# A change to a kernel

A Trainium2 kernel in raw Bass. Each change is traced through the code before it is run; then its result is given, and at the end why.

## The inputs

The reference program's inputs, by name, type and shape:

~~~text
x: float32 [6250, 512]
src: int32 [106250]
dst: int32 [106250]
L0_gnn_Wq: float32 [512, 512]
L0_gnn_bq: float32 [512]
L0_gnn_Wv: float32 [512, 512]
L0_gnn_bv: float32 [512]
L0_gnn_Wg: float32 [512, 512]
L0_gnn_bg: float32 [512]
L0_gnn_gamma: float32 [512]
L0_gnn_beta: float32 [512]
~~~

## The kernel

This version passes the check below. Parts that the changes do not touch are left out, as marked.

~~~python
from contextlib import ExitStack
import numpy as np
import concourse.bass as bass
from concourse import mybir
F32 = mybir.dt.float32
F32R = mybir.dt.float32r
F16 = mybir.dt.float16
BF16 = mybir.dt.bfloat16
I32 = mybir.dt.int32
U32 = mybir.dt.uint32
U16 = mybir.dt.uint16
ALU = mybir.AluOpType
ACT = mybir.ActivationFunctionType
AX = mybir.AxisListType
P = 128
LEAD = 18
BIG = 4096.0
UP = 1024.0
PAIR = 520
# ... lines 20 to 25 left out
def done(n):
    return n + (1 + LEAD)
def freed(n, depth):
    return n + (1 + LEAD - depth)
def build_layer(nc, x, src, dst, Wq, bq, Wv, bv, Wg, bg, gamma, beta, out):
    N, D = x.shape
    E = src.shape[0]
    B = D // P
    TILES = -(-N // P)
# ... lines 35 to 38 left out
    GROUP, STAIRS = 9, 4
# ... lines 40 to 43 left out
    RING = 9
    HOT = 6
    PAIRS = 4
# ... lines 47 to 52 left out
    FUSED = 12
    QV_TILES = TILES - FUSED
# ... lines 55 to 72 left out
    with ctx:
        def sb(name, shape, dt):
            return ctx.enter_context(nc.sbuf_tensor(name, shape, dt))
# ... lines 76 to 82 left out
        pairs = sb("pairs", [P, PAIRS, PAIR], F32)
# ... lines 84 to 86 left out
        stage = sb("stage", [P, 6, D], F32)
        combine = sb("combine", [P, D], F32)
        bias = sb("bias", [P, 2, D], F32)
        extra_row = sb("extra_row", [P, PAIR], F32)
# ... lines 91 to 99 left out
        squares_out = sb("squares_out", [P, D], BF16)[:, :]
# ... lines 101 to 106 left out
        ident_h = sb("ident_h", [P, P], F16)
        row_v_square = sb("row_v_square", [P, TILES], F32)
        cos_sin_v = sb("cos_sin_v", [P, 2 * TILES], F32)
        dinv = sb("dinv", [P, TILES], F32)
        cos_sin = sb("cos_sin", [P, 2 * TILES], F32)
        row_sum = sb("row_sum", [P, TILES], F32)
        schedule = sb("schedule", [1, 3 * TILES], I32)
        stats = sb("stats", [P, 6, 8], F32)
        moment_sums = sb("moment_sums", [P, 8], F32)
        sums = sb("sums", [P, B, 4], F32R)
        cs = sb("cs", [P, TILES, 4], F16)
        both_parts = sb("both_parts", [4, 2], F32)
        bn_parts = sb("bn_parts", [P, 3, 6], F32)
        small = sb("small", [P, 16], F32)
        first_node = sb("first_node", [P, TILES], F32)
        ones = sb("ones", [1, P], F32)
        banks = [bank(f"bank{n}") for n in range(8)]
        gcn_banks = banks[0:2]
        edge_banks = banks[6], banks[7], banks[0], banks[6]
        sum_rows = stage[0:4, 2, :]
# ... lines 127 to 136 left out
        bias_raw = nodes[:, 12 * D:13 * D]
        neg = nodes[:, 40 * D:40 * D + COLS]
        degrees = nodes[:, 42 * D:42 * D + P]
        late = 44 * D
        dst_f = nodes[:, late:late + COLS]
        dst_mod = nodes[:, late + COLS:late + 2 * COLS]
        misc = nodes[:, late + 2 * COLS:late + 2 * COLS + 600]
        undo = nodes[:, late + 2 * COLS + 600:late + 2 * COLS + 600 + P]
# ... lines 145 to 168 left out
        def halves(row):
            return row[:, 0:D // 2].bitcast(F16), row[:, D // 2:D].bitcast(F16)
# ... lines 171 to 174 left out
        def squares_until(t):
            if t < HIST_TILES:
                return min(t + 1, EARLY_SQUARES)
            return min(t + 1, EARLY_SQUARES + 3 * (t - HIST_TILES + 1))
# ... lines 179 to 184 left out
        def tile_of(ap, t, w=D):
# ... lines 186 to 195 left out
        def column(ap, c):
            return ap[:, c:c + 1] if isinstance(c, int) else ap[:, bass.ds(c, 1)]
        s = {}
        for name in (
            "setup_done", "pads_set", "dst_loaded", "src_loaded", "bias_loaded", "g_x_turned",
            "pair_hi", "pair_split", "factors_ready", "squared", "dst_placed", "own_added", "own_linked", "own_loaded", "combined_stored",
            "combine_loaded", "m_split", "v_kept", "q_biased", "rows_bias_loaded",
            "moment_split", "o_turned", "consts_set", "columns_ready", "undo_ready", "stairs_ready", "bias_summed", "degrees_flat", "degrees_turned", "chunk_indexed", "extra_indexed", "extra_staged",
# ... lines 204 to 210 stand in the diff
            "ranges_turned", "schedule_ready", "dst_staged", "bins_used", "bins_ready", "g_x_split",
            "degrees_summed", "dinv_ready", "chunk_hot",
            "extra_ready", "gcn_summed", "v_summed", "spread_step", "extremes_turned",
            "factor_spread", "cs_split", "o_split", "o_normed", "o_root1", "o_stats2",
            "o_root2", "variance_linked", "factors_linked", "norm_linked", "mix_linked",
# ... lines 216 to 223 left out
        pair_stored = [sem(f"pair_stored{n}") for n in range(PAIRS)]
# ... lines 225 to 233 left out
        def surplus_of(eng, seq):
            return eng.value_load(column(schedule, seq + 2 * TILES), min_val=0, max_val=CHUNKS - 1)
        def surplus_range(eng, seq):
            return (eng.value_load(column(schedule, seq), min_val=0, max_val=CHUNKS - 1),
                    eng.value_load(column(schedule, seq + TILES), min_val=PER_TILE, max_val=CHUNKS - 1 + PER_TILE))
        def chunk_number(seq, k):
            return seq * PER_TILE + k
        def nth(t):
            return (t + FUSED) % TILES
        def q_tile(t):
            return tile_of(nodes, nth(t))
# ... lines 245 to 249 left out
            return SIN_AT + 3 * t
        def out_at(n):
# ... lines 252 to 258 stand in the diff
            return operands_f16[:, g % 4, 0:D], operands_f16[:, g % 4, D:2 * D]
        def m_values(g):
# ... lines 261 to 269 stand in the diff
            return t // QV_RING + (v_slot(t) > 0) * (FUSED // 2) if t < QV_TILES else nth(t) // 2
        def in_flight(begin, tiles, q):
# ... lines 272 to 275 left out
        def _(sp):
# ... lines 277 to 290 left out
            def g_load(t):
# ... lines 292 to 294 left out
                else:
                    sp.wait_ge(s["g_x_turned"], freed(t, 2 if t < WIDE + 2 else 4))
                sp.dma_start(stage[0:r, n, :], dram_rows(x, t, r)).then_inc(g_x_loaded[n], 16)
# ... lines 298 to 306 left out
            sp.dma_start(bias[:, 0, :], row(bq)).then_inc(s["bias_loaded"], 16)
            sp.dma_start(bias[:, 1, :], row(bv)).then_inc(s["bias_loaded"], 16)
# ... lines 309 to 315 left out
            def table_store(t):
                sp.wait_ge(s["pair_split"], t + 1)
                sp.dma_start(dram_rows(table, t, P), pairs[:, t % PAIRS, :]).then_inc(pair_stored[t % PAIRS], 16)
            def x_load(t, j):
                sp.wait_ge(s["q_summed"], done(nth(FULL - QV_RING + j)) if t < QV_RING else freed(nth(t), QV_RING))
                both = plain(operands[:, :, :]).rearrange("p (l n) d -> p l n d", l=2)[:, :, 1 + j, :]
                sp.dma_start(both, xt_view(t)).then_inc(x_loaded[j], 16)
            for t in range(0, TILES):
# ... lines 324 to 329 left out
                if t < QV_TILES:
# ... lines 331 to 333 left out
            for n in range(4):
                sp.wait_ge(xt_stored[n], 16 * len(range(n, QV_TILES, 4)))
# ... lines 336 to 339 left out
            for n in range(PAIRS):
                sp.wait_ge(pair_stored[n], 16 * len(range(n, TILES, PAIRS)))
            def own_load(seq):
                sp.wait_ge(s["own_added"], freed(seq, 1))
# ... lines 344 to 350 stand in the diff
                sp.wait_ge(s["m_split"], freed(g, 4))
                sp.dma_start(m_values(g), dram_rows(values, g % TILES, P)).then_inc(mv_loaded[g % 4], 16)
            def combined_load(n):
                sp.wait_ge(o_stored[n % 4], n // 4 * 16)
                sp.wait_ge(s["combined_stored"], n * 16 + 16)
                sp.dma_start(stage[:, 2 + n % 4, :], dram_rows(combined, n, P)).then_inc(oc_loaded[n % 4], 16)
            def out_x_load(n, r):
                sp.wait_ge(s["o_stats2"], freed(n, 2))
                sp.dma_start(stage[0:r, n % 2, :], dram_rows(x, n, r)).then_inc(ox_loaded[n % 2], 16)
            for q in range(-HEAD, STEPS):
# ... lines 361 to 363 left out
                if q >= 0 and k == 10:
                    sp.wait_ge(v_stored[v_slot(seq)], 16 * (v_stores_before(seq) + 1))
                    combine_load(seq)
                for t, at in in_flight(qv_at, QV_TILES, q):
                    if at == 4 and t + QV_RING < QV_TILES:
                        x_load(t + QV_RING, t % QV_RING)
                if q == ANGLES:
                    for t in (FULL - 1, FULL, QV_TILES - 3, QV_TILES - 2, QV_TILES - 1):
                        sp.wait_ge(v_stored[v_slot(t)], 16 * (v_stores_before(t) + 1))
                    sp.wait_ge(s["v_kept"], done(TILES - 1))
                    sp.wait_ge(s["q_biased"], done(TILES - 1))
                    sp.dma_start(bias[:, 1, :], row(bg)).then_inc(s["rows_bias_loaded"], 16)
                    sp.dma_start(bias[:, 0, :], row(gamma)).then_inc(s["rows_bias_loaded"], 16)
# ... lines 377 to 384 left out
                if q == OUT_AT:
                    sp.wait_ge(s["moment_split"], 8)
                    sp.dma_start(bias[:, 1, :], row(beta)).then_inc(s["rows_bias_loaded"], 16)
# ... lines 388 to 395 left out
        def _(pool):
# ... lines 397 to 413 left out
            pool.sem_inc(s["chunk_indexed"], LEAD)
            pool.sem_inc(s["extra_indexed"], LEAD)
            pool.sem_inc(s["extra_staged"], LEAD)
# ... lines 417 to 427 left out
            for n in range(PAIRS):
                pool.wait_ge(pair_stored[n], 16 * len(range(n, TILES, PAIRS)))
            extras_done = pool.alloc_register("pool_extras")
            pool.reg_mov(extras_done, 0)
            def lay_out(seq):
                first = pool.value_load(column(schedule, seq), min_val=0, max_val=CHUNKS - 1)
# ... lines 434 to 443 left out
            def gather_tile(seq, surplus):
# ... lines 445 to 447 left out
                for k in range(PER_TILE):
                    if k == LAY_OUT and seq + 1 < TILES:
                        following = lay_out(seq + 1)
                    if chunk_number(seq, k) >= RING:
                        pool.wait_ge(s["chunk_summed"], freed(chunk_number(seq, k), RING))
                    pool.indirect_dma_start(
# ... lines 454 to 461 stand in the diff
                        had = pool.snap(extras_done)
                        wait_apart(pool, s["extra_summed"], had + LEAD)
                        pool.tensor_copy(extra_dst[:, :], column(dst_cols, c)).then_inc(s["extra_staged"], 1)
                        wait_apart(pool, s["extra_staged"], had + (1 + LEAD))
                        pool.tensor_scalar(extra_dst[:, :], extra_dst[:, :], float(seq * P), None, ALU.subtract)
                        pool.tensor_copy(extra_index[:, :], column(src_cols, c))\
                            .then_inc(s["extra_indexed"], 1)
                        wait_apart(pool, s["extra_indexed"], had + (1 + LEAD))
                        pool.indirect_dma_start(
                            out=extra_row[:, :], out_offset=None, in_=table,
# ... lines 472 to 476 left out
            for seq in range(0, TILES):
                surplus = gather_tile(seq, surplus)
# ... lines 479 to 486 stand in the diff
            act.dma_start(raws[0], Wg.rearrange("(k p) n -> p k n", p=P)).then_inc(s["g_raw_loaded"], 16)
            round_weight(0, "g_raw_loaded", g_hi)
            def g_step(t, n, r):
# ... lines 490 to 492 left out
                act.wait_ge(s["g_summed"], freed(t, 4))
                if t - 4 < QV_TILES:
                    act.wait_ge(xt_stored[t % 4], t // 4 * 16)
                else:
                    act.wait_ge(s["q_summed"], done(nth(t - 4)))
                act.copy(x_hi, turned).then_inc(s["g_x_hi"], 1)
# ... lines 499 to 509 stand in the diff
                act.wait_ge(s["factors_ready"], factors_for(n))
                act.wait_ge(pair_stored[n % PAIRS], n // PAIRS * 16)
                act.activation(halves(pairs[:, n % PAIRS, :])[0], tile_of(nodes, n), ACT.Copy,
                               scale=column(row_factor, n)).then_inc(s["pair_hi"], 1)
            def stairs(b):
                act.wait_ge(s["bins_used"], freed(b, 2))
                for n in range(STAIRS):
                    last = act.activation(mod_hot[b % 2][:, HOTS + n, :], iota_bf[:, :], ACT.Sign,
                                          bias=column(stair_edge, b * STAIRS + n))
                last.then_inc(s["stairs_ready"], 1)
# ... lines 520 to 531 stand in the diff
                act.activation(q, q, ACT.Relu).then_inc(s["q_rect"], 1)
            def q_root(t):
                st = stats[:, nth(t) % 3, :]
                act.wait_ge(s["q_stats"], done(nth(t)))
                act.activation(st[:, 2:3], st[:, 1:2], ACT.Sqrt, bias=ln_eps).then_inc(s["q_root"], 1)
# ... lines 537 to 551 stand in the diff
                if QV_TILES <= u - 3 < TILES:
                    q_normalise(u - 3)
            g_step(0, 0, P)
            g_step(1, 1, P)
            for t in range(0, TILES):
# ... lines 557 to 576 left out
                if t == 40:
                    act.wait_ge(s["limits_ready"], 1)
                if t == 47:
# ... lines 580 to 586 stand in the diff
            for n in range(pairs_until(TILES - 1), TILES):
                pair_hi(n)
            for u in (TILES, TILES + 1, TILES + 2):
                beside_g(u)
            def store_combined(seq):
                act.wait_ge(s["gcn_combined"], done(seq))
                act.dma_start(dram_rows(combined, seq, P), combine[:, 0:D]).then_inc(s["combined_stored"], 16)
            def m_round(g):
                v_hi, _ = m_parts(g)
                act.wait_ge(s["m_summed"], freed(g, 4))
                act.wait_ge(mv_loaded[g % 4], g // 4 * 16 + 16)
                act.activation(v_hi, m_values(g), ACT.Copy, scale=column(cos_sin_v, g % TILES * 2 + g // TILES))\
                    .then_inc(s["m_hi"], 1)
            def moments_hi(sweep):
                for b in range(B):
                    act.wait_ge(s["moment_ready"], 4 * sweep + b + 1)
                    act.activation(weights[:, 2 * sweep, b, :], stage[:, 2 + b, :], ACT.Copy, scale=moment_down)\
                        .then_inc(s["moment_hi"], 1)
            def o_round(n, slot):
                act.wait_ge(s["o_turned"], done(n))
                act.wait_ge(s["o_products"], freed(n, 2))
                act.copy(operands[:, 2 * slot, :], turned_banks[slot][:, :]).then_inc(s["o_hi"], 1)
            def o_root(n, j, which):
                st = stats[:, j, :]
                act.wait_ge(s[f"o_stats{which}"], done(n))
                act.activation(operands[:, 5 + n % 2, :], stage[:, 2 + j, :], ACT.Square, bias=st[:, 1:2],
                               accum_out=st[:, 2:3]).then_inc(s[f"o_squared{which}"], 1)
                act.wait_ge(s[f"o_squared{which}"], n + 1)
                act.activation(st[:, 2:3], st[:, 2:3], ACT.Sqrt, bias=ln_eps, scale=1.0 / D)\
                    .then_inc(s[f"o_root{which}"], 1)
            def o_last(n, j, r):
                z = stage[0:r, 2 + j, :]
                act.wait_ge(s["o_final"], done(n))
                act.activation(z, z, ACT.Identity, scale=stats[0:r, j, 3:4], bias=stats[0:r, j, 4:5])\
                    .then_inc(s["o_scaled2"], 1)
                act.wait_ge(s["o_scaled2"], done(n))
                act.dma_start(dram_rows(out, n, r), z).then_inc(o_stored[j], 16)
            for q in range(-HEAD, STEPS + DRAIN):
                seq, k = q // PER_TILE, q % PER_TILE
                if 0 < q < STEPS and seq > 0 and k == 6:
                    store_combined(seq - 1)
# ... lines 628 to 640 stand in the diff
                    act.wait_ge(s["cos_sin_ready"], 1)
                    act.activation(cs[:, :, 0:2], cos_sin[:, :].rearrange("p (t c) -> p t c", c=2), ACT.Copy, scale=UP)\
                        .then_inc(s["cs_rounded"], 1)
# ... lines 644 to 667 left out
        def _(dve):
            def linked(name, item, count):
# ... lines 670 to 675 left out
                    else:
                        dve.wait_ge(s[name], item * count + step[0])
# ... lines 678 to 686 stand in the diff
            dve.memset(ones[:, :], 1.0).then_inc(s["ident_ready"], 1)
            dve.memset(row_sum[:, :], 0.0)
            dve.wait_ge(s["consts_set"], 3)
            dve.tensor_copy(ident_h[:, :], ident[:, :]).then_inc(s["ident_ready"], 1)
# ... lines 691 to 693 left out
            dve.tensor_tensor(g_lo, raws[0], plain(g_hi), ALU.subtract).then_inc(s["raw_split"], 1)
# ... lines 695 to 712 left out
            across = lambda ap: ap.unsqueeze(1).to_broadcast(wide)
            down = lambda ap: ap.unsqueeze(2).to_broadcast(wide)
            def factors(a, b):
                square, scale, factor = row_square[:, a:b], row_scale[:, a:b], row_factor[:, a:b]
                dve.wait_ge(s["squared"], b)
# ... lines 718 to 725 left out
            def pair_split(n):
                pair = pairs[:, n % PAIRS, :]
                hi, lo = halves(pair)
                dve.wait_ge(s["pair_hi"], n + 1)
                dve.scalar_tensor_tensor(lo, tile_of(nodes, n), column(row_factor, n), hi, ALU.mult, ALU.subtract)
                dve.tensor_copy(scale_of(pair), column(row_scale, n)).then_inc(s["pair_split"], 1)
            def between_tiles(t):
# ... lines 733 to 737 left out
                if t == 1:
                    dve.wait_ge(s["bias_loaded"], 48)
                    dve.tensor_tensor(bias[:, 1, :], bias[:, 1, :], bias_raw, ALU.add).then_inc(s["bias_summed"], 1)
                if 3 <= t < 3 + 4 * B and t % 2:
                    n, b = 1 + (t - 3) // (2 * B), (t - 3) // 2 % B
                    dve.wait_ge(s["raw_rounded"], n + 1)
                    dve.tensor_tensor(weights[:, 2 * n - 1, b, :], raws[n][:, b, :], plain(weights[:, 2 * n - 2, b, :]),
                                      ALU.subtract).then_inc(s["raw_split"], 1)
# ... lines 746 to 792 left out
                if t == 41:
                    link(dve.tensor_tensor(col[0:TILES, 1:2], col[0:TILES, 1:2], col[0:TILES, 2:3], ALU.max))
                    dve.tensor_tensor(col[0:TILES, 3:4], col[0:TILES, 1:2], col[0:TILES, 2:3], ALU.subtract)                        .then_inc(s["ranges_ready"], 1)
# ... lines 796 to 798 left out
                if t == 45:
                    dve.wait_ge(s["schedule_ready"], 1)
                    dve.sem_inc(s["setup_done"], 1)
            def bins(b):
                c0, half = b * GROUP, b % 2
                dve.wait_ge(s["bins_used"], freed(b, 2))
                dve.tensor_tensor(div_hot[half][:, :, 0:TILES],
                                  iota_bf[:, 0:TILES].unsqueeze(1).to_broadcast([P, GROUP, TILES]),
                                  dst_div[:, c0:c0 + GROUP].unsqueeze(2).to_broadcast([P, GROUP, TILES]), ALU.is_equal)
                for c in range(HOTS):
                    last = dve.tensor_scalar(mod_hot[half][:, c, :], iota_bf[:, :], column(dst_mod, c0 + c), None,
                                             ALU.is_equal)
                last.then_inc(s["bins_ready"], 1)
            def g_split(t, n, r):
# ... lines 813 to 815 left out
                dve.wait_ge(s["g_x_hi"], done(t))
                dve.tensor_tensor(x_lo, turned, plain(x_hi), ALU.subtract).then_inc(s["g_x_split"], 1)
# ... lines 818 to 824 stand in the diff
            def q_bias(t):
                dve.wait_ge(s["q_summed"], done(nth(t)))
                dve.tensor_tensor(q_tile(t), banks[5 + t % QV_RING if t < QV_TILES else 0][:, :], bias[:, 0, :],
                                  ALU.add).then_inc(s["q_biased"], 1)
            def q_variance(t):
                j = nth(t) % 3
                link = linked("variance_linked", nth(t), 1)
                dve.wait_ge(s["q_rect"], done(nth(t)))
                link(dve.bn_stats(bn_parts[:, j, :], q_tile(t)))
                dve.bn_aggr(stats[:, j, 0:2], bn_parts[:, j, :]).then_inc(s["q_stats"], 1)
            def q_factors(t):
                st = stats[:, nth(t) % 3, :]
                link = linked("factors_linked", nth(t), 1)
                dve.wait_ge(s["q_root"], done(nth(t)))
                link(dve.reciprocal(st[:, 3:4], st[:, 2:3]))
                dve.scalar_tensor_tensor(st[:, 4:5], st[:, 0:1], -1.0, st[:, 3:4],
                                         ALU.mult, ALU.mult).then_inc(s["q_scaled"], 1)
            def q_pair(t):
# ... lines 843 to 859 stand in the diff
                if t < HIST_TILES:
                    bins(3 * t)
# ... lines 862 to 872 left out
                if group[2] == TILES:
                    factors(*group[0:2])
# ... lines 875 to 881 stand in the diff
                dve.wait_ge(s["dst_staged"], seq + 1)
                dve.tensor_scalar(dst_in_tile[:, at:at + PER_TILE], dst_slots[:, at:at + PER_TILE], float(seq * P), None,
                                  ALU.subtract).then_inc(s["dst_placed"], 1)
            def chunk(seq, k):
# ... lines 886 to 894 left out
                dve.wait_ge(s["chunk_summed"], freed(n, HOT))
                dve.tensor_scalar(one_hot[:, k % HOT, :], iota_bf[:, :],
                                  column(dst_in_tile, seq % 2 * PER_TILE + k), scale_of(row), ALU.is_equal, ALU.mult)\
                    .then_inc(s["chunk_hot"], 1)
            def add_own(seq):
# ... lines 900 to 902 left out
                hi, lo = halves(own_rows)
                link(dve.scalar_tensor_tensor(combine[:, :], hi, column(own_scale, seq), combine[:, :],
                                              ALU.mult, ALU.add))
                dve.scalar_tensor_tensor(combine[:, :], lo, column(own_scale, seq), combine[:, :],
                                         ALU.mult, ALU.add).then_inc(s["own_added"], 1)
            def extra_chunks(seq, surplus):
                with dve.If(surplus > 0):
                    with dve.Fori(0, surplus):
                        had = dve.snap(extras_done)
                        dve.wait_ge(s["extra_summed"], had + LEAD)
                        dve.wait_ge(s["extra_landed"], had * 16 + 16)
                        dve.tensor_scalar(extra_hot[:, :], iota_bf[:, :], extra_dst[:, 0:1],
                                          scale_of(extra_row), ALU.is_equal, ALU.mult).then_inc(s["extra_ready"], 1)
# ... lines 916 to 924 left out
            def spread_extremes():
                dve.wait_ge(s["q_kept"], done(TILES - 1))
                dve.wait_ge(s["v_squared"], done(TILES - 1))
# ... lines 928 to 946 left out
            def reduce_angles():
# ... lines 948 to 959 left out
                dve.tensor_scalar(pair[:, :, 0], turns, -1.0, HALF_PI, ALU.mult, ALU.add).then_inc(s["angle_ready"], 1)
# ... lines 961 to 966 left out
            def m_split(g):
                v_hi, v_lo = m_parts(g)
                dve.wait_ge(s["m_hi"], done(g))
                dve.scalar_tensor_tensor(v_lo, m_values(g), column(cos_sin_v, g % TILES * 2 + g // TILES), v_hi,
                                         ALU.mult, ALU.subtract).then_inc(s["m_split"], 1)
            def moments(sweep):
                dve.wait_ge(s["m_summed"], done(sweep * TILES + FULL))
# ... lines 974 to 984 left out
                for b in range(B):
                    at = 2 * b + sweep
                    dve.scalar_tensor_tensor(stage[:, 2 + b, :], bias[:, 1, :], moment_sums[:, at:at + 1],
                                             banks[3 + b][:, :], ALU.mult, ALU.add).then_inc(s["moment_ready"], 1)
# ... lines 989 to 993 left out
            def o_split(n, slot):
                dve.wait_ge(s["o_hi"], done(n))
                dve.tensor_tensor(operands[:, 2 * slot + 1, :], turned_banks[slot][:, :],
                                  plain(operands[:, 2 * slot, :]), ALU.subtract).then_inc(s["o_split"], 1)
            def o_norm(n, slot):
                st = stats[:, 4 + slot, :]
# ... lines 1000 to 1007 left out
                dve.tensor_scalar(st[:, 4:6], pair, st[:, 7:8], None, ALU.mult).then_inc(s["o_norm_ready"], 1)
# ... lines 1009 to 1011 left out
            def o_mix(n, j):
                z, slot = stage[:, 2 + j, :], n % 2
                link = linked("mix_linked", n, 2)
                dve.wait_ge(s["o_products"], done(n))
                dve.wait_ge(s["o_norm_ready"], done(n))
# ... lines 1017 to 1026 left out
            def o_affine(n, j):
                z, st = stage[:, 2 + j, :], stats[:, j, :]
                link = linked("affine_linked", n, 4)
                dve.wait_ge(s["o_root1"], done(n))
# ... lines 1031 to 1034 left out
                total = dve.scalar_tensor_tensor(z, z, 0.0, stage[:, n % 2, :], ALU.max, ALU.add,
                                                 accum_out=st[:, 0:1])
                less_mean(link, j, total).then_inc(s["o_stats2"], 1)
            def o_factors(n, j):
                st = stats[:, j, :]
                link = linked("o_factors_linked", n, 1)
                dve.wait_ge(s["o_root2"], done(n))
                link(dve.reciprocal(st[:, 3:4], st[:, 2:3]))
                dve.tensor_tensor(st[:, 4:5], st[:, 1:2], st[:, 3:4], ALU.mult)\
                    .then_inc(s["o_final"], 1)
            for q in range(-HEAD, STEPS + DRAIN):
# ... lines 1046 to 1055 left out
                        add_own(seq)
                if q == STEPS:
                    combine_tile(FULL)
# ... lines 1059 to 1064 stand in the diff
                        q_variance(t)
                    if at == late(t, 13):
# ... lines 1067 to 1072 stand in the diff
                    scale_angles()
                if q == ANGLES + 2:
                    reduce_angles()
                if q == ANGLES + 5:
                    split_angles()
                if q == ANGLES + 6:
                    m_split(0)
                    m_split(1)
                for t, at in in_flight(cos_at, TILES, q):
                    if at == 1:
                        m_split(2 + t)
                if q == COS_END:
                    moments(0)
                for t, at in in_flight(sin_at, TILES, q):
                    if at == 1 and t + 2 < TILES:
                        m_split(2 + t + TILES)
                if q == SIN_END:
                    moments(1)
                    o_split(0, 0)
                if q == OUT_AT + 2:
                    dve.wait_ge(s["rows_bias_loaded"], 48)
                for n, at in in_flight(out_at, TILES, q):
                    if at == 5 and n < FULL:
                        o_split(n + 1, (n + 1) % 2)
# ... lines 1097 to 1105 left out
        def _(pe):
            for name in ("g_x_turned", "g_summed", "bins_used", "chunk_summed", "gcn_summed",
                         "v_summed", "q_summed", "m_summed", "o_turned", "o_normed", "o_products"):
                pe.sem_inc(s[name], LEAD)
            pe.sem_inc(s["extra_summed"], LEAD)
# ... lines 1111 to 1156 left out
            def g_turn(t):
                n, r = t % 2, rows_of(t)
                pe.wait_ge(g_x_loaded[x_slot(t)], 16 * x_loads_until(t))
                pe.wait_ge(s["g_x_split"], freed(t, 2))
                turn(banks[1 + n], stage[:, x_slot(t), :], r).then_inc(s["g_x_turned"], 1)
# ... lines 1162 to 1170 left out
            def g_product(t, n, r, blocks):
                pairs = [((operands[:, t % 4, b * P:b * P + r], operands[:, 4 + t % 4, b * P:b * P + r]),
                          (g_hi[:, b, :], g_lo[:, b, :])) for b in blocks]
                return products(banks[3 + n][0:r, :], pairs, blocks[0] == 0, blocks[-1] == B - 1)
            def x_product(bank_, slot, blocks, which):
                pairs = [((operands[:, slot, b * P:(b + 1) * P], operands[:, 4 + slot, b * P:(b + 1) * P]),
                          (weights[:, which, b, :], weights[:, which + 1, b, :])) for b in blocks]
                return products(bank_[:, :], pairs, blocks[0] == 0, blocks[-1] == B - 1)
            def qv_beside_g(t):
                if t == QV_TILES:
                    pe.wait_ge(s["raw_split"], 1 + 2 * B)
                else:
                    pe.wait_ge(s["v_kept"], done(nth(t) - 1))
                x_product(banks[5], t % 4, range(B), 2).then_inc(s["v_summed"], 1)
                if t > QV_TILES:
                    pe.wait_ge(s["q_biased"], done(nth(t) - 1))
                x_product(banks[0], t % 4, range(B), 0).then_inc(s["q_summed"], 1)
            def g_tile(t, n, r):
# ... lines 1189 to 1191 left out
                pe.wait_ge(s["g_kept"], freed(t, 2))
# ... lines 1193 to 1213 left out
            def chunk(seq, k):
                hi, lo = halves(row_ring[k % RING])
                if k == 0:
                    pe.wait_ge(s["gcn_combined"], freed(seq, 2))
# ... lines 1218 to 1222 left out
            def end_tile(seq, surplus):
                with pe.If(surplus > 0):
                    with pe.Fori(0, surplus):
                        had = pe.snap(extras_done)
                        pe.wait_ge(s["extra_ready"], had + 1)
                        hi, lo = halves(extra_row)
# ... lines 1229 to 1235 left out
            def qv_step(t, at):
                j = t % QV_RING
                if at == 0:
# ... lines 1239 to 1243 left out
                    if t >= QV_RING:
                        pe.wait_ge(s["v_kept"], freed(nth(t), QV_RING))
                        pe.wait_ge(s["q_biased"], freed(nth(t), QV_RING))
# ... lines 1247 to 1249 left out
                if at == 2:
                    if t == 0:
                        pe.wait_ge(s["v_kept"], done(FUSED - 1))
# ... lines 1253 to 1267 left out
            def m_products(g, blocks):
                t, sweep = g % TILES, g // TILES
                r = rows_of(t)
# ... lines 1271 to 1283 stand in the diff
            def m_begin(sweep):
                if sweep == 0:
# ... lines 1286 to 1291 stand in the diff
                pe.wait_ge(s["m_split"], done(sweep * TILES))
                if sweep == 0:
# ... lines 1294 to 1298 left out
            def m_step(sweep, t, at):
                g = t + sweep * TILES
                if at == 0:
                    pe.wait_ge(s["m_split"], done(g))
                if at < 3:
                    last = m_products(g, ([0, 1], [2], [3])[at])
                    if at == 2:
                        last.then_inc(s["m_summed"], 1)
# ... lines 1307 to 1312 left out
            def o_turn(n, slot):
                pe.wait_ge(s["o_split"], freed(n, 2))
                pe.wait_ge(s["o_norm_ready"], freed(n, 2))
                for b in range(B):
                    block, cols = turned_banks[slot][:, b * P:(b + 1) * P], slice(b * P, (b + 1) * P)
                    hi, lo = halves(q_tile(n))
# ... lines 1319 to 1321 left out
            def o_pairs(slot, blocks):
                hi, lo = operands[:, 2 * slot, :], operands[:, 2 * slot + 1, :]
# ... lines 1324 to 1330 left out
            def o_product(which, slot, blocks):
                pairs = [(f, (weights[:, 2 * which, b, :], weights[:, 2 * which + 1, b, :]))
                         for b, f in zip(blocks, o_pairs(slot, blocks))]
                return products(banks[3 + 2 * slot + which][:, :], pairs, blocks[0] == 0, blocks[-1] == B - 1)
            def out_step(n, at):
                slot = n % 2
                if at == 0:
                    if n < FULL:
                        o_turn(n + 1, (n + 1) % 2)
                    pe.wait_ge(s["o_split"], done(n))
                    pe.wait_ge(s["o_stats1"], freed(n, 2))
# ... lines 1342 to 1353 left out
                if at == 5:
                    o_product(1, slot, [3]).then_inc(s["o_products"], 1)
            for q in range(-HEAD, STEPS + DRAIN):
# ... lines 1357 to 1379 left out
                if q == 0:
                    pe.wait_ge(s["q_biased"], done(FUSED - 1))
# ... lines 1382 to 1402 left out
~~~

## The check

Each version is built for the chip and then run in the instruction-level simulator with its race detector on. The run must end, and the outputs must be finite and agree with the reference within bounds. A version can fail by a data race, a semaphore race, a deadlock, NaN or inf, wrong values, a read of memory that it has not written, or a refusal by the build. The simulator fills memory that was never written with NaN and refuses most reads of bytes that still belong to an earlier tile.

## Change 1, to the kernel above

~~~diff
--- before.py
+++ after.py
@@ -204,7 +204,7 @@
             "chunk_summed", "extra_landed", "extra_summed", "raw_rounded",
             "g_summed", "g_x_hi", "g_kept", "degrees_kept", "root_taken",
             "gcn_combined", "q_summed", "q_rect", "q_stats", "q_root", "q_scaled",
-            "q_kept", "q_hi", "q_paired", "v_squared", "angle_ready", "cos_sin_ready", "m_summed", "m_hi", "moment_ready",
+            "q_kept", "q_roomed", "q_hi", "q_paired", "late_roomed", "late_hi", "late_paired", "v_squared", "angle_ready", "cos_sin_ready", "m_summed", "m_hi", "moment_ready",
             "moment_hi", "sums_kept", "sums_turned", "cs_rounded", "o_products", "o_hi", "o_norm_ready", "o_stats1", "o_squared1", "o_squared2",
             "o_final", "o_scaled2", "dve_chain", "edges_f", "ident_ready", "raw_split",
             "edges_turned", "edges_kept", "limits_ready", "limits_turned", "ranges_ready",
@@ -252,7 +252,7 @@
             return OUT_AT + 7 * n
         def out_late(n, at):
             return at if n < FULL else at + max(0, STEPS - 7 - out_at(FULL))
-        LAST_TILE = {4: 4, 7: 3, 9: 4, 10: 5, 12: 6, 13: 7, 15: 9, 17: 11}
+        LAST_TILE = {4: 4, 7: 3, 9: 4, 10: 5, 12: 6, 13: 7, 15: 9, 16: 10, 17: 11}
         def late(t, at):
             return LAST_TILE[at] if t == QV_TILES - 1 else at
         def m_parts(g):
@@ -261,9 +261,11 @@
             return plain(operands[:, 4 + g % 4, :])
         def q_room(t):
             n = nth(t) % 2
-            if t < QV_TILES:
-                return stage[:, n, :]
-            return extra_row[:, 0:D] if n else combine[:, 0:D]
+            return stage[:, n, :] if t < QV_TILES else pairs[:, 1 + n, 0:D]
+        def pair_at(n):
+            return 8 + 12 * n
+        def squares_room(t):
+            return pairs[:, 3, 0:D] if t < QV_TILES else combine[:, 0:D]
         def v_slot(t):
             return t % QV_RING if t < QV_TILES else 1 + nth(t) % 2
         def v_stores_before(t):
@@ -344,7 +346,7 @@
                 sp.dma_start(own_rows, dram_rows(table, seq, P)).then_inc(s["own_loaded"], 16)
             def combine_load(seq):
                 if seq == 0:
-                    sp.wait_ge(s["q_paired"], done(FUSED - 1))
+                    sp.wait_ge(s["v_squared"], done(FUSED - 1))
                 sp.wait_ge(s["combined_stored"], seq * 16)
                 sp.dma_start(combine[:, :], dram_rows(values, seq, P)).then_inc(s["combine_loaded"], 16)
             def v_load(g):
@@ -454,8 +456,6 @@
                         out=plain(row_ring[k % RING]), out_offset=None, in_=table,
                         in_offset=bass.IndirectOffsetOnAxis(ap=index_slots[:, at + k:at + k + 1], axis=0)
                     ).then_inc(landed[k % RING], 16)
-                if seq == 0:
-                    pool.wait_ge(s["q_paired"], done(FUSED - 1))
                 with pool.If(surplus > 0):
                     first, end = surplus_range(pool, seq)
                     with pool.Fori(first + PER_TILE, end) as c:
@@ -479,8 +479,9 @@
         @block.scalar
         def _(act):
             for name in ("g_x_hi", "g_kept", "stairs_ready", "q_rect", "q_root",
-                         "q_kept", "q_hi", "v_squared", "m_hi", "o_hi", "o_root1", "o_root2", "o_scaled2"):
+                         "q_kept", "late_hi", "m_hi", "o_hi", "o_root1", "o_root2", "o_scaled2"):
                 act.sem_inc(s[name], LEAD)
+            act.sem_inc(s["q_hi"], LEAD + FUSED)
             def round_weight(n, name, hi):
                 act.wait_ge(s[name], 16)
                 act.copy(hi, raws[n]).then_inc(s["raw_rounded"], 1)
@@ -499,11 +500,9 @@
             def g_keep(t, n, r):
                 act.wait_ge(s["g_summed"], done(t))
                 act.copy(tile_of(nodes, t)[0:r, :], banks[3 + n][0:r, :]).then_inc(s["g_kept"], 1)
-            def square(n, t):
+            def square(n):
                 act.wait_ge(s["g_kept"], done(n))
                 act.wait_ge(s["squared"], n)
-                if t - 1 > QV_TILES:
-                    act.wait_ge(s["v_squared"], done(t - 2 - QV_TILES))
                 act.activation(squares_out, tile_of(nodes, n), ACT.Square, accum_out=column(row_square, n))\
                     .then_inc(s["squared"], 1)
             def pair_hi(n):
@@ -520,12 +519,6 @@
             def v_store(t):
                 act.wait_ge(s["v_kept"], done(nth(t)))
                 act.dma_start(dram_rows(values, t, P), stage[:, 3 + v_slot(t), :]).then_inc(v_stored[v_slot(t)], 16)
-            def v_square(t, squares):
-                act.wait_ge(s["squared"], squares)
-                if nth(t) > 0:
-                    act.wait_ge(s["v_squared"], done(nth(t) - 1))
-                act.activation(squares_out, stage[:, 3 + v_slot(t), :], ACT.Square,
-                               accum_out=column(row_v_square, t)).then_inc(s["v_squared"], 1)
             def q_rectify(t):
                 q = q_tile(t)
                 act.wait_ge(s["q_biased"], done(nth(t)))
@@ -537,15 +530,22 @@
             def q_normalise(t):
                 q, st = q_tile(t), stats[:, nth(t) % 3, :]
                 act.wait_ge(s["q_scaled"], done(nth(t)))
-                act.wait_ge(s["q_paired"], freed(nth(t), 2))
-                act.activation(q_room(t), q, ACT.Relu, scale=st[:, 3:4], bias=st[:, 4:5],
+                if t < QV_TILES:
+                    act.wait_ge(s["q_paired"], freed(nth(t), 2))
+                act.activation(q_room(t) if t < QV_TILES else q, q, ACT.Relu, scale=st[:, 3:4], bias=st[:, 4:5],
                                accum_out=column(row_sum, t)).then_inc(s["q_kept"], 1)
+            def q_first_half(t):
                 act.wait_ge(s["q_kept"], done(nth(t)))
-                act.activation(halves(q)[0], q_room(t), ACT.Copy, scale=UP).then_inc(s["q_hi"], 1)
+                act.activation(halves(q_tile(t))[0], q_room(t), ACT.Copy, scale=UP).then_inc(s["q_hi"], 1)
+            def late_first_half(n):
+                t = QV_TILES + n
+                act.wait_ge(s["late_paired"], freed(n, 2))
+                act.copy(q_room(t), q_tile(t)).then_inc(s["late_roomed"], 1)
+                act.wait_ge(s["late_roomed"], n + 1)
+                act.activation(halves(q_tile(t))[0], q_room(t), ACT.Copy, scale=UP).then_inc(s["late_hi"], 1)
             def beside_g(u):
                 if QV_TILES <= u - 1 < TILES:
                     v_store(u - 1)
-                    v_square(u - 1, squares_until(min(u, TILES - 1)))
                     q_rectify(u - 1)
                 if QV_TILES <= u - 2 < TILES:
                     q_root(u - 2)
@@ -580,7 +580,7 @@
                     act.wait_ge(s["ranges_turned"], 1)
                 g_keep(t, t % 2, rows_of(t))
                 for n in range(squares_until(t - 1), squares_until(t)):
-                    square(n, t)
+                    square(n)
                 for n in range(pairs_until(t - 1), pairs_until(t)):
                     pair_hi(n)
                 beside_g(t)
@@ -628,13 +628,17 @@
                 for t, at in in_flight(qv_at, QV_TILES, q):
                     if at == 6:
                         v_store(t)
-                        v_square(t, TILES)
                     if at == late(t, 9):
                         q_rectify(t)
                     if at == late(t, 12):
                         q_root(t)
                     if at == late(t, 15):
                         q_normalise(t)
+                    if at == late(t, 16):
+                        q_first_half(t)
+                for n in range(FUSED):
+                    if q == pair_at(n):
+                        late_first_half(n)
                 if q == ANGLES + 2:
                     act.wait_ge(s["angle_ready"], 1)
                     act.activation(cos_sin[:, :], cos_sin[:, :], ACT.Sin).then_inc(s["cos_sin_ready"], 1)
@@ -678,9 +682,10 @@
                 return link
             link = linked("dve_chain", 0, 0)
             for name in ("g_x_split", "bins_ready", "own_added", "gcn_combined",
-                         "v_kept", "q_biased", "q_stats", "q_scaled", "q_paired", "m_split", "o_split", "o_norm_ready",
+                         "v_kept", "q_biased", "q_stats", "q_scaled", "late_paired", "v_squared", "m_split", "o_split", "o_norm_ready",
                          "o_stats1", "o_stats2", "o_final", "chunk_hot"):
                 dve.sem_inc(s[name], LEAD)
+            dve.sem_inc(s["q_paired"], LEAD + FUSED)
             extras_done = dve.alloc_register("dve_extras")
             dve.reg_mov(extras_done, 0)
             dve.memset(ln_eps, LN_EPS).then_inc(s["ident_ready"], 1)
@@ -818,7 +823,6 @@
             def v_keep(t):
                 slot = v_slot(t)
                 dve.wait_ge(v_stored[slot], v_stores_before(t) * 16)
-                dve.wait_ge(s["v_squared"], freed(nth(t), 2))
                 dve.wait_ge(s["v_summed"], done(nth(t)))
                 dve.tensor_tensor(stage[:, 3 + slot, :], banks[2 + t % QV_RING if t < QV_TILES else 5][:, :], bias[:, 1, :],
                                   ALU.add).then_inc(s["v_kept"], 1)
@@ -843,17 +847,28 @@
                 hi, lo = halves(q_tile(t))
                 dve.wait_ge(s["q_hi"], done(nth(t)))
                 dve.scalar_tensor_tensor(lo, q_room(t), UP, hi, ALU.mult, ALU.subtract).then_inc(s["q_paired"], 1)
+            def late_pair(n):
+                t = QV_TILES + n
+                hi, lo = halves(q_tile(t))
+                dve.wait_ge(s["late_hi"], done(n))
+                dve.scalar_tensor_tensor(lo, q_room(t), UP, hi, ALU.mult, ALU.subtract).then_inc(s["late_paired"], 1)
+            def v_square(t):
+                v = stage[:, 3 + v_slot(t), :]
+                dve.wait_ge(s["v_kept"], done(nth(t)))
+                if nth(t) > 0:
+                    dve.wait_ge(s["v_squared"], done(nth(t) - 1))
+                dve.scalar_tensor_tensor(squares_room(t), v, 1.0, v, ALU.mult, ALU.mult,
+                                         accum_out=column(row_v_square, t)).then_inc(s["v_squared"], 1)
             def keep_beside_g(u):
                 if QV_TILES <= u - 1 < TILES:
                     v_keep(u - 1)
                     q_bias(u - 1)
+                    v_square(u - 1)
             def beside_g(u):
                 if QV_TILES <= u - 2 < TILES:
                     q_variance(u - 2)
                 if QV_TILES <= u - 3 < TILES:
                     q_factors(u - 3)
-                if QV_TILES <= u - 4 < TILES:
-                    q_pair(u - 4)
             g_split(0, 0, P)
             g_split(1, 1, P)
             for t in range(0, TILES):
@@ -875,7 +890,7 @@
             for n in range(pairs_until(TILES - 1), TILES):
                 pair_split(n)
             keep_beside_g(TILES)
-            for u in (TILES, TILES + 1, TILES + 2, TILES + 3):
+            for u in (TILES, TILES + 1, TILES + 2):
                 beside_g(u)
             def place_in_tile(seq):
                 at = seq % 2 * PER_TILE
@@ -1059,6 +1074,8 @@
                 for t, at in in_flight(qv_at, QV_TILES, q):
                     if at == 4:
                         v_keep(t)
+                    if at == 5:
+                        v_square(t)
                     if at == late(t, 7):
                         q_bias(t)
                     if at == late(t, 10):
@@ -1067,6 +1084,9 @@
                         q_factors(t)
                     if at == late(t, 17):
                         q_pair(t)
+                for n in range(FUSED):
+                    if q == pair_at(n) + 3:
+                        late_pair(n)
                 if q == ANGLES:
                     spread_extremes()
                 if q == ANGLES + 1:
@@ -1271,13 +1291,14 @@
                 f_hi, f_lo = halves(q_tile(t))
                 v_hi, v_lo = m_parts(g)
                 f, v = (f_hi[0:r], f_lo[0:r]), (v_hi[0:r], v_lo[0:r])
+                angles = cs[0:r, t, :].unsqueeze(1).to_broadcast([r, P // 4, 4])
                 for b in blocks:
                     f_b = f[0][:, b * P:(b + 1) * P], f[1][:, b * P:(b + 1) * P]
                     if sweep == 0 and b == 0:
-                        pe.matmul(banks[7][0:4, :], cs[0:r, t, :], f[0], start=False, stop=False,
+                        pe.matmul(banks[7][:, :], angles, f[0], start=False, stop=False,
                                   skip_group_check=True)
                     if sweep == 0 and b == 1:
-                        pe.matmul(banks[7][0:2, :], cs[0:r, t, 0:2], f[1], start=False, stop=False,
+                        pe.matmul(banks[7][:, :], angles, f[1], start=False, stop=False,
                                   skip_group_check=True)
                     last = products(banks[3 + b][:, :], [(f_b, v)], False, False)
                 return last
@@ -1286,6 +1307,7 @@
                     pe.wait_ge(s["v_kept"], done(TILES - 1))
                     pe.wait_ge(s["q_biased"], done(TILES - 1))
                     pe.wait_ge(s["q_paired"], done(TILES - 1))
+                    pe.wait_ge(s["late_paired"], done(FUSED - 1))
                     pe.wait_ge(s["cs_split"], 1)
                 else:
                     pe.wait_ge(s["moment_ready"], 4)
~~~

### Trace

1. The hunks in order.
   - Names: adds `q_roomed`, `late_roomed`, `late_hi`, `late_paired`.
   - `LAST_TILE` gains 16: 10.
   - `q_room` for late tiles becomes `pairs[:, 1 + n, 0:D]`. `pair_at(n)` and `squares_room` (`pairs` slot 3, or `combine`) are new.
   - SP: `combine_load(0)` waits on `v_squared` instead of `q_paired`.
   - Pool: the `q_paired` wait before `extra_row` is gone.
   - ACT: leads change, `v_square` goes, the late `q_normalise` works in place, and `q_first_half` and `late_first_half` are separate.
   - DVE: leads change, `v_square` and `late_pair` are added, late `q_pair` is dropped.
   - PE: `banks[7][0:4]` and `[0:2]` become `[:, :]` with a broadcast stationary operand, plus a `late_paired` wait in `m_begin`.

2. Counter leads. With LEAD = 18, done(n) = n + 19. For late tiles nth(t) is 0..11; for t = 0, nth is 12.
   - `q_hi` starts at 18 + 12 = 30, and `q_pair(0)` waits for done(12) = 31, the first `q_first_half`.
   - `q_paired` starts at 30. `q_normalise(0)` waits freed(12, 2) = 29 and passes. `q_normalise(2)` waits 31, so `q_pair(0)` must have finished with stage slot 0.
   - At the end, done(TILES - 1) needs 30 + QV_TILES, which is 18 + TILES. Counts agree.

3. `late_hi` and `late_paired` start at 18.
   - n = 0 waits freed(0, 2) = 17 and passes; `late_roomed` then needs 1; `late_pair(0)` needs 19.
   - n = 2 at q = 32 needs `late_paired` 19, given by `late_pair(0)` at q = 11.
   - n = 11 runs at q = 140 and 143, and `m_begin` waits for done(11) = 30, which is 18 + 12.
   - `q_roomed` has no printed use, so it does no harm. Closed, no cycle.

4. `v_squared` is now led and incremented by DVE alone: late tiles give 19..30, then t = 0 gives 31. `v_square` waits for `v_kept` done(nth), issued earlier on the same queue in both places (`v_keep(u - 1)` first; at == 4 before at == 5), so the read of `stage` is ordered as the Trainium skill's VectorE page demands for a same-engine read-after-write. `spread_extremes` still waits `v_squared` done(TILES - 1).

5. Can `v_keep`, without its old `v_squared` wait, overwrite a V row still being squared? Late slots repeat every second tile. `v_keep` of nth 2 follows `v_square` of nth 1, which waited `done(0)`. The QV ring slots repeat no sooner. The DMA reader is held by `v_stored[slot]`. Closed by `dve.wait_ge(s["v_squared"], done(nth(t) - 1))`.

6. `combine` as a scratch for squares: late writes come from DVE before the main loop, each behind the previous one. The next writer is `combine_load(0)`, behind `v_squared` >= 30, which is all twelve late squares. The old users of `combine` and `extra_row` as rooms have vanished, so the removed Pool wait protected nothing that remains. In the main loop `extra_row` is then written by its gather only.

7. `pairs` slot 3 as scratch by `v_square(0)`: is the last table store from that slot finished? `pair_hi` confirms only the previous use of a slot. Pool waits for every `pair_stored` before `lay_out`, and DVE waits for `dst_staged` in `place_in_tile`. If `place_in_tile(0)` precedes the first `v_square`, the order holds. The increment of `dst_staged` and the place of that call are in left-out lines. A chunk's row comes from a gather that Pool issues after the same waits, so DVE is ordered from its first chunk in any case. Only a `v_square` before both would be loose. Nothing printed shows that.

8. `pairs` slots 1 and 2, written by ACT `late_first_half(n)`, slot 1 first at q = 8. ACT has no direct `pair_stored` wait for the last stores. It passes `v_store(t)` at at == 6, behind `v_kept` from DVE, so it inherits DVE's order if that V was kept after DVE met Pool. The schedule `qv_at` is left out. By n = 1 at q = 20 this is easier still. A residual risk stays on n = 0 only.

9. The late read in `late_first_half(n)` has no `q_kept` wait, though `q_normalise` wrote `q` on ACT. Is that read-after-write loose? Late 0 is normalised in `beside_g(QV_TILES + 3)`. One step later ACT issues `q_rectify(QV_TILES + 3)`; `q_variance` on DVE waits its `q_rect`, and ACT's `q_root` for that tile waits the resulting `q_stats`. The Trainium skill's PSUM page gives ScalarE a strict FIFO queue, and that round trip covers a finished later ACT instruction. This reaches n up to 8. For n = 9, q is 116, where `q_first_half(0)` has presumably waited `q_kept` done(12). Closed as far as the printed order reaches, with the FIFO as support.

10. Inside `late_first_half`, the copy fills the room and `late_roomed` is awaited before `halves(q)[0]` is overwritten and the room read. `late_pair` reads room and `hi` behind `late_hi`, then writes the other half, which nobody reads any more. Results equal the old ones: the same Relu, the same UP, the same subtraction.

11. The split of `q_normalise` and `q_first_half` for QV tiles: 15, 16 and 17 are successive steps, and for the last tile 9, 10 and 11. `q_first_half` waits `q_kept` done(nth), already incremented on its own queue, and `q_pair` comes after. For the last two tiles the `in_flight` offsets keep the same difference of six between 15/9, 16/10 and 17/11, so the order of `q_hi` follows that of `q_kept`.

12. PE: `angles` is [r, 32, 4], a 128-column stationary fp16 operand whose repeated dimension has step 0 inside the partition; dim 0 still steps rows. The output has 128 partitions by 512 fp32, one bank. Rows 0..3 hold what they held, except that the `f[1]` product now reaches rows 2 and 3, adding the small low-angle times low-value term. That term belongs to the full product and is tiny.

13. Rows 4..127 of bank 7 accumulate too, with `start=False`, on what the seed leaves there. Bank 7 is `banks[5 + t % QV_RING]`, written in full by the Q products if QV_RING is 3, and the Q reads are over behind `q_biased` done(TILES - 1). `sum_rows` is `stage[0:4, ...]`, so only four rows appear to be taken out. The has_written bits on trn2 cover a quadrant, so rows 0..3 keep the seed's state. The seed itself is in left-out lines. `cs` columns 2..3 are ready behind `cs_split`.

14. Weighing: counters, rooms and widths agree. The riskiest new access is the reuse of `pairs` against the final table stores; Pool's loop `pool.wait_ge(pair_stored[n], ...)`, carried on by `dst_staged` and the gathers, closes it if DVE meets it first. A race there would be the first alternative, and a refusal of the broadcast stationary operand the second. The forecast is a pass.

Verdict before the run: it passes the check (chance of passing: 69 in 100).

### Result

The version was refused by the build.

~~~text
AssertionError: matmul: the stationary operand (lhsT) lowers to [[196, 128], [0, 32], [1, 4]], which must be a [K, M] pattern with exactly one free dimension (got 3 dims including the partition dim); slice or rearrange lhsT so its free dims merge (the compiler back end: "RHS AP can only have one free dimension")
  line 1125, in build_layer: @block.tensor
  line 1389, in _: m_step(0, t, at)
  line 1326, in m_step: last = m_products(g, ([0, 1], [2], [3])[at])
  line 1298, in m_products: pe.matmul(banks[7][:, :], angles, f[0], start=False, stop=False,
~~~

## Trying a fix

The build refuses `pe.matmul(banks[7][:, :], angles, f[0], ...)`. The stationary operand lowers to `[[196, 128], [0, 32], [1, 4]]`: a `cs` row has 196 elements, so `TILES` is 49, and `[r, P // 4, 4]` puts a repeat of step 0 over the four angles. Steps 0 and 1 cannot merge, while only one free dimension is allowed. Step 12 accepted this shape; the added `angles` line set it off, and the `f[1]` product shares it. A repair that keeps the 128 columns can take them at step 1 with tile t's four angles first. A window from column 4t does: its other rows hold later tiles' angles, which are likely never read. Tile 48 ends at column 320, so 124 zeroed columns must follow. `squares_out` has 512 two-byte columns and likely no late use, so no space is added.

~~~diff
--- before.py
+++ after.py
@@ -115,5 +115,6 @@
         moment_sums = sb("moment_sums", [P, 8], F32)
         sums = sb("sums", [P, B, 4], F32R)
-        cs = sb("cs", [P, TILES, 4], F16)
+        angle_row = squares_out.bitcast(F16)
+        cs = angle_row[:, 0:4 * TILES].rearrange("p (t c) -> p t c", c=4)
         both_parts = sb("both_parts", [4, 2], F32)
         bn_parts = sb("bn_parts", [P, 3, 6], F32)
@@ -1090,4 +1091,5 @@
                 if q == ANGLES:
                     spread_extremes()
+                    dve.memset(angle_row[:, 4 * TILES:4 * TILES + P - 4], 0.0)
                 if q == ANGLES + 1:
                     scale_angles()
@@ -1292,5 +1294,5 @@
                 v_hi, v_lo = m_parts(g)
                 f, v = (f_hi[0:r], f_lo[0:r]), (v_hi[0:r], v_lo[0:r])
-                angles = cs[0:r, t, :].unsqueeze(1).to_broadcast([r, P // 4, 4])
+                angles = angle_row[0:r, 4 * t:4 * t + P]
                 for b in blocks:
                     f_b = f[0][:, b * P:(b + 1) * P], f[1][:, b * P:(b + 1) * P]
~~~

Each stationary operand becomes one run of 128 columns, for both products. The zeros follow the `q_kept` wait in `spread_extremes`, after ACT's squares, and precede DVE's `m_split` increments that PE awaits. The SBUF total falls. Risks are a late use of `squares_out` in a left-out line, a left-out use of `cs` that needs a tensor handle, the start of `banks[7]` beyond row 3, and the `pairs` reuse that the refusal hid. A pass is more likely than not. Chance of passing: 66 in 100.

The patched version failed with a data race.

~~~text
RaceCondition: Single-core race (core 0)
WRITE(pairs) without proper synchronization with prior op READ(pairs) that updates pair_stored3 to 192, but this WRITE only waited on pair_stored3 >= 176. The prior op is SDMA packets on HWDGE queue of SP (qSPDynamicHW) engines 0,1,2,3,4,5,6,7,8,9,10,11,12,13,14,15 (#147 on engine 0).
Prior Instruction I-341 :  SP DMACopy wait:S[pair_split]>=48 out=[dt.float32@scaled_g_set+3128320:[[520, 128], [1, 520]]] in=[dt.float32@pairs_set+1560:[[2080, 128], [1, 520]]] queue=qSPDynamicHW mode=Copy oob_is_err=True cce_op=AluOpType.bypass single_packet=False ant_dge_precooked=True  update:S[pair_stored3]+=16
[cut]
~~~

### A second try, on top of the first

The run shows the refusal gone; a fault that it hid now shows. The write sits in slot 3 of `pairs`, at column 1560 of a 2080-column row. `TILES` is 49, so slot 3 takes 12 stores and `pair_stored[3]` ends at 192. The wait for 176 counts 11: ACT's `pair_hi(47)` asked for that before it refilled the slot. Store 47, which waits for `pair_split` 48, may still be reading when `v_square(0)` writes `squares_room(0)`. The message is cut before it names the writer, but `v_square` is the printed new one. Pool's waits, on which step 7 leaned, come too late or never reach DVE. `late_first_half` has no direct wait for the last stores from slots 1 and 2 either. The patch makes each first writer wait for its slot's full count.

~~~diff
--- before.py
+++ after.py
@@ -542,4 +542,6 @@
                 t = QV_TILES + n
                 act.wait_ge(s["late_paired"], freed(n, 2))
+                if n < 2:
+                    act.wait_ge(pair_stored[1 + n], 16 * len(range(1 + n, TILES, PAIRS)))
                 act.copy(q_room(t), q_tile(t)).then_inc(s["late_roomed"], 1)
                 act.wait_ge(s["late_roomed"], n + 1)
@@ -856,4 +858,6 @@
             def v_square(t):
                 v = stage[:, 3 + v_slot(t), :]
+                if t == 0:
+                    dve.wait_ge(pair_stored[3], 16 * len(range(3, TILES, PAIRS)))
                 dve.wait_ge(s["v_kept"], done(nth(t)))
                 if nth(t) > 0:
~~~

The waits ask for 192 in each of slots 1, 2 and 3, the final counts, so no store can add to them later. The stores themselves wait only for `pair_split`, which DVE finishes before its main loop, and SP's waits ahead of them are met before that loop too, so no cycle arises. Later writers of each slot follow its first one. What remains is a further hidden fault: a left-out use of `pairs`, the missing `q_kept` wait in `late_first_half`, or the start of `banks[7]`. A pass is somewhat likelier than not. Chance of passing: 68 in 100.

The patched version passed the check.

The pass bears out the wait on slot 3 and two guesses at left-out lines in the first try: that sharing `squares_out` does no harm, and that nothing needs rows 4 to 127 of bank 7. Both patches cure their faults; the patched version was not run on a chip. No run tested the two ACT waits alone. "come too late or never reach DVE" also guesses at left-out lines. The 128-column products stay, with later tiles' angles or zeros in place of the repeats; the first square and the first two late halves now wait for the last stores of their slots.

## Why change 1 failed

The rule comes from the message: outside DoubleRow, a stationary operand has one free dimension after merging. Free pairs with counts above 1, like these, merge only if the outer step equals the inner step times the inner count, here 4, and the broadcast's is 0. Before the change `cs[0:r, t, :]` was one run.

The second fault has its own rule: a compute engine may rewrite a buffer that a DMA reads only once it knows that DMA complete, here by the full count of its semaphore. Before the change no printed line reused `pairs` as a room after the table stores, and each refill waited for its slot's previous store.

On a chip. The build refuses this version, so no program exists and nothing reaches a chip.

The trace in hindsight. Step 12 went wrong. It described the operand rightly, "[r, 32, 4], a 128-column stationary fp16 operand whose repeated dimension has step 0", then tested only that dim 0 steps rows, and never whether the free dimensions merge.

Step 14 named the refusal only as second alternative, below a possible race. A refusal by the build comes first on every schedule.

That race was real too. Step 7 saw that a `v_square` ahead of DVE's meeting with Pool "would be loose", but closed it with "Nothing printed shows that", when no printed line showed the opposite either. Step 8 left a "residual risk" on the first late tile for the same reason, and step 14 forecast a pass on the same unshown order. The run raced on slot 3; the patched version waits for the full `pair_stored` count in slots 1 to 3.

To carry over. When a change gives a matmul without DoubleRow a broadcast or rearranged stationary operand, write out its [step, count] pairs and check that the free ones merge into one. A step of 0 over an inner run of step 1 does not. When it reuses a buffer that a DMA reads, find the printed wait for the last DMA's full count on the engine that writes, or on one whose later signal that engine waits for.
